# A change to a kernel

A Trainium2 kernel in raw Bass. Each change is traced through the code before it is run; then its result is given, and at the end why.

## The reference

~~~python
import numpy as np
import jax
import jax.numpy as jnp
def _softmax(x, axis=-1):
    return jax.nn.softmax(x, axis=axis)
def _gelu(x):
    return jax.nn.gelu(x, approximate=True)
def _silu(x):
    return jax.nn.silu(x)
def _sigmoid(x):
    return jax.nn.sigmoid(x)
def _layernorm(x, axis=-1, eps=1e-05):
    m = jnp.mean(x, axis=axis, keepdims=True)
    v = jnp.var(x, axis=axis, keepdims=True)
    return (x - m) / jnp.sqrt(v + eps)
def _scatter_add(tgt, idx, src, axis=0):
    return tgt.at[idx].add(src)
def _segment_sum(src, seg, n):
    return jax.ops.segment_sum(src, seg, n)
kernel_name = 'mk_rec_standalone_d1_rec_r8_3430cf'
def setup_inputs(seed: int=0):
    np.random.seed(seed)
    _w = jnp.asarray
    def _rec_inputs():
        import jax
        import jax.numpy as jnp
        _rk = jax.random.key(seed)
        r_state = -0.000928989 + 1.00043 * jax.random.normal(jax.random.fold_in(_rk, 1), (1024, 256), jnp.float32)
        r_token = jax.random.randint(jax.random.fold_in(_rk, 2), (1024,), 49, 31986, jnp.int32)
        return (r_state, r_token)
    r_state, r_token = _rec_inputs()
    def _L0_rec_setup():
        import jax, jax.numpy as jnp
        import numpy as np
        VOCAB = 4000
        HIDDEN = 256
        NLAYERS = 6
        BATCH = 512
        key = jax.random.key(seed)
        k1, k2, k3, k4 = jax.random.split(key, 4)
        state = jax.random.normal(k1, (BATCH, HIDDEN), dtype=jnp.float32)
        token = jax.random.randint(k2, (BATCH,), 0, VOCAB, dtype=jnp.int32)
        ih = jax.random.normal(k3, (NLAYERS, VOCAB, HIDDEN), dtype=jnp.float32) * 0.02
        hh = jax.random.normal(k4, (NLAYERS, HIDDEN, HIDDEN), dtype=jnp.float32) * 0.02
        return {'state': state, 'token': token, 'ih': ih, 'hh': hh}
    _L0_rec_all = _L0_rec_setup()
    _L0_rec_in = {k: v for k, v in _L0_rec_all.items() if k in ('ih', 'hh')}
    del _L0_rec_all
    return {'r_state': r_state, 'r_token': r_token, 'L0_rec_ih': _L0_rec_in['ih'], 'L0_rec_hh': _L0_rec_in['hh']}
def reference(r_state, r_token, L0_rec_ih, L0_rec_hh):
    import jax
    import jax.numpy as jnp
    def _L0_rec_ref(state, token, ih, hh):
        import jax, jax.numpy as jnp
        import numpy as np
        VOCAB = 4000
        HIDDEN = 256
        NLAYERS = 6
        BATCH = 512
        n_layers = ih.shape[0]
        for i in range(n_layers):
            gate = ih[i][token]
            state = jnp.tanh(state + jnp.matmul(state, hh[i]) * gate)
        return state
    y = _L0_rec_ref(r_state, r_token, L0_rec_ih, L0_rec_hh)
    return y
_drawn_inputs = setup_inputs
def setup_inputs(seed=0):
    import zlib
    import numpy as np
    out = dict(_drawn_inputs(seed))
    spreads = {}
    factors = {'L0_rec_ih': 3.854, 'L0_rec_hh': 3.835}
    for name, (base, spread) in spreads.items():
        noise = np.random.default_rng([zlib.crc32(name.encode()), seed]).standard_normal(out[name].shape)
        drawn = base * np.exp(spread * noise) if base else spread * noise
        out[name] = jnp.asarray(drawn.astype(out[name].dtype))
    for name, factor in factors.items():
        out[name] = (out[name] * factor).astype(out[name].dtype)
    return out
~~~

## The kernel

This version passes the check below.

~~~python
import concourse.bass as bass
from concourse import mybir
from contextlib import ExitStack
P = 128
BATCH = 1024
HIDDEN = 256
LAYERS = 6
VOCAB = 4000
KC = HIDDEN // P
QUARTERS = 4
LAST_QUARTER = QUARTERS - 1
QB = BATCH // QUARTERS
TILES = BATCH // P
TPQ = TILES // QUARTERS
PART_LAYERS = [6]
PARTS = len(PART_LAYERS)
FIRST_LAYER = [sum(PART_LAYERS[:h]) for h in range(PARTS)]
STEPS = LAYERS * QUARTERS
LAST_LAYER = STEPS - QUARTERS
WARM_UP = 12
HALF = LAYERS // 2 * HIDDEN
FIRST_HALF, SECOND_HALF = slice(0, HALF), slice(HALF, 2 * HALF)
PLAIN_TILES = [0, 1]
FILLED_TILES = list(range(2, TILES - 1))
DVE_FILLS = len(FILLED_TILES[0::2]) + 1
ACT_FILLS = len(FILLED_TILES[1::2])
DVE_LOW_STATE = [0, 1, 2, 3]
POOL_LOW_STATE = [4, 5, 6, 8, 7] + list(range(9, LAST_LAYER))
DVE_LOW_WEIGHTS = [1, 2]
POOL_LOW_WEIGHTS = {5: 3, 9: 4, 13: 5}
ROUND_BEHIND = {0: 2, 4: 3, 8: 4, 12: 5}
def recurrent_cells(nc, state_t, token, gate_rows, hh, out_t):
    f32, f32r = mybir.dt.float32, mybir.dt.float32r
    i32, u32 = mybir.dt.int32, mybir.dt.uint32
    ALU, ACT = mybir.AluOpType, mybir.ActivationFunctionType
    table = gate_rows[0]
    half_table = table.rearrange("v (h n) -> (v h) n", n=HALF)
    last_row = table[VOCAB - 1:VOCAB, :]
    state_v = state_t.rearrange("(c p) (q b) -> q p c b", p=P, q=QUARTERS)
    out_v = out_t.rearrange("(c p) (q b) -> q p c b", p=P, q=QUARTERS)
    out_tile = out_t.rearrange("(c p) (t b) -> t p c b", p=P, t=TILES)
    w_v = hh.rearrange("l (c p) n -> l p c n", p=P)
    with ExitStack() as ctx:
        def sb(name, shape, dt):
            return ctx.enter_context(nc.sbuf_tensor(name, shape, dt))
        def sem(name):
            return ctx.enter_context(nc.semaphore(name))
        def quarter_sems(name):
            return [sem(f"{name}{q}") for q in range(QUARTERS)]
        tok = sb("tok", [P, TILES], i32)
        tok_held = sb("tok_held", [P, TILES], f32)
        wrap = sb("wrap", [P, TILES], f32)
        row_of = sb("row_of", [P, TILES], i32)
        half_of = sb("half_of", [P, TILES], i32)
        gate = sb("gate", [P, TILES, LAYERS * HIDDEN], f32)
        w = sb("w", [P, LAYERS, KC, HIDDEN], f32)
        wr = sb("wr", [P, LAYERS, KC, 2, HIDDEN], f32r)
        s = sb("s", [P, QUARTERS, KC, QB], f32)
        sh = sb("sh", [P, QUARTERS, KC, QB], f32r)
        sl = sb("sl", [P, QUARTERS, KC, QB], f32r)
        pre = sb("pre", [P, QUARTERS, KC, QB], f32)
        gp = sb("gp", [P, QUARTERS, TPQ, HIDDEN], f32)
        ident = sb("ident", [P, P], f32)
        prod = [ctx.enter_context(nc.psum_tensor(f"prod{q}", [P, TPQ, HIDDEN], f32)) for q in range(QUARTERS)]
        turned = [ctx.enter_context(nc.psum_tensor(f"turned{q}", [P, KC, QB], f32)) for q in range(QUARTERS)]
        last_prod = [prod[LAST_QUARTER], prod[0]]
        last_turned = [turned[LAST_QUARTER], turned[0]]
        tok_in = sem("tok_in")
        last_in = [sem(f"last_in{i}") for i in range(2)]
        state_in = quarter_sems("state_in")
        w_in = [sem(f"w_in{l}") for l in range(LAYERS)]
        gate_in = [sem(f"gate_in{t}") for t in range(TILES)]
        plain_in = [sem(f"plain_in{t}") for t in PLAIN_TILES]
        ident_zero = sem("ident_zero")
        ident_ready = sem("ident_ready")
        index_step = sem("index_step")
        halves_ready = sem("halves_ready")
        rows_ready = sem("rows_ready")
        filled_dve = sem("filled_dve")
        filled_act = sem("filled_act")
        wh_ready = sem("wh_ready")
        wl_dve = sem("wl_dve")
        wl_pool = sem("wl_pool")
        prod_ready = quarter_sems("prod_ready")
        gated = quarter_sems("gated")
        turn_ready = quarter_sems("turn_ready")
        pre_ready = quarter_sems("pre_ready")
        sh_ready = quarter_sems("sh_ready")
        s_ready = quarter_sems("s_ready")
        sl_dve = quarter_sems("sl_dve")
        sl_pool = quarter_sems("sl_pool")
        end_prod = sem("end_prod")
        end_gated = sem("end_gated")
        end_turn = sem("end_turn")
        end_pre = sem("end_pre")
        end_s = sem("end_s")
        out_done = sem("out_done")
        def done(n):
            return n // QUARTERS + 1
        with nc.Block() as block:
            @block.sync
            def _(sp):
                def load_state(q):
                    sp.dma_start(s[:, q], state_v[q]).then_inc(state_in[q], 16)
                def load_weights(l):
                    sp.dma_start(w[:, l], w_v[l]).then_inc(w_in[l], 16)
                def load_last(i, columns):
                    sp.dma_start(gate[:, TILES - 1, columns], last_row[:, columns].to_broadcast([P, HALF])).then_inc(last_in[i], 16)
                load_state(0)
                load_weights(0)
                load_last(0, FIRST_HALF)
                load_last(1, SECOND_HALF)
                load_state(1)
                load_state(2)
                load_weights(1)
                load_state(3)
                for l in range(2, LAYERS):
                    load_weights(l)
                for q in range(QUARTERS - 1):
                    sp.wait_ge(s_ready[q], LAYERS)
                    sp.dma_start(out_v[q], s[:, q]).then_inc(out_done, 16)
                for t in range(TPQ):
                    if t == 0:
                        sp.wait_ge(s_ready[LAST_QUARTER], LAYERS)
                    else:
                        sp.wait_ge(end_s, t)
                    sp.dma_start(out_tile[LAST_QUARTER * TPQ + t],
                                 s[:, LAST_QUARTER, :, t * P:(t + 1) * P]).then_inc(out_done, 16)
                sp.wait_ge(out_done, 16 * (QUARTERS - 1 + TPQ))
            @block.gpsimd
            def _(pool):
                nc.gpsimd.memset(ident[:, :], 0.0).then_inc(ident_zero, 1)
                pool.wait_ge(ident_zero, 1)
                nc.gpsimd.affine_select(out=ident[:, :], in_=ident[:, :], compare_op=ALU.not_equal, fill=1.0,
                                        base=0, pattern=[[-1, P]], channel_multiplier=1).then_inc(ident_ready, 1)
                def gather_plain(t):
                    nc.gpsimd.indirect_dma_start(
                        gate[:, t, FIRST_HALF], None, half_table,
                        bass.IndirectOffsetOnAxis(half_of[:, t:t + 1].bitcast(u32), 0),
                    ).then_inc(plain_in[t], 16)
                def gather(t):
                    if t in FILLED_TILES:
                        i = FILLED_TILES.index(t)
                        pool.wait_ge([filled_dve, filled_act][i % 2], i // 2 + 1)
                    else:
                        pool.wait_ge(filled_dve, DVE_FILLS)
                        pool.wait_ge(filled_act, ACT_FILLS)
                    nc.gpsimd.indirect_dma_start(
                        gate[:, t], None, table,
                        bass.IndirectOffsetOnAxis(row_of[:, t:t + 1].bitcast(u32), 0),
                        bounds_check=VOCAB - 2, oob_is_err=False,
                    ).then_inc(gate_in[t], 16)
                def gather_second_half(t):
                    pool.wait_ge(filled_dve, DVE_FILLS)
                    nc.gpsimd.indirect_dma_start(
                        gate[:, t, SECOND_HALF], None, half_table,
                        bass.IndirectOffsetOnAxis(half_of[:, t:t + 1].bitcast(u32), 0),
                        element_offset=HALF, bounds_check=2 * (VOCAB - 2), oob_is_err=False,
                    ).then_inc(gate_in[t], 16)
                def low_state(n):
                    q = n % QUARTERS
                    pool.wait_ge(s_ready[q], done(n))
                    nc.gpsimd.tensor_tensor(sl[:, q], s[:, q], sh[:, q].bitcast(f32), ALU.subtract).then_inc(sl_pool[q], 1)
                def low_weights(l):
                    pool.wait_ge(wh_ready, l)
                    nc.gpsimd.tensor_tensor(wr[:, l, :, 1], w[:, l], wr[:, l, :, 0].bitcast(f32), ALU.subtract).then_inc(wl_pool, 1)
                pool.wait_ge(halves_ready, 1)
                for t in PLAIN_TILES:
                    gather_plain(t)
                pool.wait_ge(rows_ready, 1)
                for t in FILLED_TILES:
                    gather(t)
                gather(TILES - 1)
                for t in PLAIN_TILES:
                    gather_second_half(t)
                for n in POOL_LOW_STATE:
                    low_state(n)
                    if n in POOL_LOW_WEIGHTS:
                        low_weights(POOL_LOW_WEIGHTS[n])
            @block.scalar
            def _(act):
                act.dma_start(tok[:, :], token).then_inc(tok_in, 16)
                def fill(t):
                    for i in range(2):
                        act.wait_ge(last_in[i], 16)
                    nc.scalar.copy(gate[:, t], gate[:, TILES - 1]).then_inc(filled_act, 1)
                def round_weights(l):
                    act.wait_ge(w_in[l], 16)
                    nc.scalar.copy(wr[:, l, :, 0], w[:, l]).then_inc(wh_ready, 1)
                def tanh(n):
                    q = n % QUARTERS
                    act.wait_ge(pre_ready[q], done(n))
                    if n < LAST_LAYER:
                        nc.scalar.activation(sh[:, q], pre[:, q], ACT.Tanh).then_inc(sh_ready[q], 1)
                    nc.scalar.activation(s[:, q], pre[:, q], ACT.Tanh).then_inc(s_ready[q], 1)
                for t in FILLED_TILES[1::2]:
                    fill(t)
                round_weights(1)
                for n in [0, 1, 2, 4, 3, 5, 6, 8, 7] + list(range(9, STEPS - 1)):
                    tanh(n)
                    if n in ROUND_BEHIND:
                        round_weights(ROUND_BEHIND[n])
                q = LAST_QUARTER
                act.wait_ge(pre_ready[q], LAYERS)
                nc.scalar.activation(s[:, q, :, 0:P], pre[:, q, :, 0:P], ACT.Tanh).then_inc(s_ready[q], 1)
                act.wait_ge(end_pre, 1)
                nc.scalar.activation(s[:, q, :, P:QB], pre[:, q, :, P:QB], ACT.Tanh).then_inc(end_s, 1)
            @block.vector
            def _(dve):
                dve.wait_ge(tok_in, 16)
                nc.vector.tensor_scalar(tok_held[:, :], tok[:, :], -float(VOCAB), float(VOCAB - 1), ALU.max, ALU.min).then_inc(index_step, 1)
                dve.wait_ge(index_step, 1)
                nc.vector.tensor_scalar(wrap[:, :], tok_held[:, :], 0.0, 2.0 * VOCAB, ALU.is_lt, ALU.mult).then_inc(index_step, 1)
                dve.wait_ge(index_step, 2)
                nc.vector.scalar_tensor_tensor(half_of[:, :], tok_held[:, :], 2.0, wrap[:, :], ALU.mult, ALU.add).then_inc(halves_ready, 1)
                dve.wait_ge(halves_ready, 1)
                nc.vector.tensor_scalar(row_of[:, :], half_of[:, :], 0.5, None, ALU.mult).then_inc(rows_ready, 1)
                def fill(t):
                    for i in range(2):
                        dve.wait_ge(last_in[i], 16)
                    nc.vector.tensor_copy(gate[:, t], gate[:, TILES - 1]).then_inc(filled_dve, 1)
                def fill_second_halves():
                    nc.vector.tensor_copy(gate[:, 0:2, SECOND_HALF],
                                          gate[:, TILES - 1, SECOND_HALF].unsqueeze(1).to_broadcast([P, 2, HALF])).then_inc(filled_dve, 1)
                def low_weights(l):
                    dve.wait_ge(wh_ready, l)
                    nc.vector.tensor_tensor(wr[:, l, :, 1], w[:, l], wr[:, l, :, 0].bitcast(f32), ALU.subtract).then_inc(wl_dve, 1)
                def low_state(n):
                    q = n % QUARTERS
                    dve.wait_ge(s_ready[q], done(n))
                    nc.vector.tensor_tensor(sl[:, q], s[:, q], sh[:, q].bitcast(f32), ALU.subtract).then_inc(sl_dve[q], 1)
                def gates_of(n, first, count):
                    l, q = divmod(n, QUARTERS)
                    return gate[:, q * TPQ + first:q * TPQ + first + count, l * HIDDEN:(l + 1) * HIDDEN]
                def gating(n):
                    q = n % QUARTERS
                    dve.wait_ge(prod_ready[q], done(n))
                    for t in range(q * TPQ, (q + 1) * TPQ):
                        first = t in PLAIN_TILES and n // QUARTERS < LAYERS // 2
                        dve.wait_ge(plain_in[t] if first else gate_in[t], 16)
                    nc.vector.tensor_tensor(gp[:, q], prod[q][:, :, :], gates_of(n, 0, TPQ), ALU.mult).then_inc(gated[q], 1)
                def sum_up(n):
                    q = n % QUARTERS
                    dve.wait_ge(turn_ready[q], done(n))
                    nc.vector.tensor_tensor(pre[:, q], turned[q][:, :, :], s[:, q], ALU.add).then_inc(pre_ready[q], 1)
                for t in FILLED_TILES[0::2]:
                    fill(t)
                fill_second_halves()
                gating(0)
                low_weights(1)
                sum_up(0)
                gating(1)
                low_state(0)
                sum_up(1)
                gating(2)
                gating(4)
                low_state(1)
                sum_up(2)
                sum_up(4)
                gating(3)
                gating(5)
                low_state(2)
                low_weights(2)
                sum_up(3)
                gating(6)
                sum_up(5)
                low_state(3)
                sum_up(6)
                gating(8)
                sum_up(8)
                gating(7)
                sum_up(7)
                gating(9)
                for n in range(10, STEPS - 1):
                    sum_up(n - 1)
                    gating(n)
                q, n = LAST_QUARTER, STEPS - 1
                dve.wait_ge(prod_ready[q], LAYERS)
                nc.vector.tensor_tensor(gp[:, q, 0:1], last_prod[0][:, 0:1, :], gates_of(n, 0, 1), ALU.mult).then_inc(gated[q], 1)
                sum_up(n - 1)
                dve.wait_ge(end_prod, 1)
                nc.vector.tensor_tensor(gp[:, q, 1:2], last_prod[1][:, 1:2, :], gates_of(n, 1, 1), ALU.mult).then_inc(end_gated, 1)
                dve.wait_ge(turn_ready[q], LAYERS)
                nc.vector.tensor_tensor(pre[:, q, :, 0:P], last_turned[0][:, :, 0:P], s[:, q, :, 0:P], ALU.add).then_inc(pre_ready[q], 1)
                dve.wait_ge(end_turn, 1)
                nc.vector.tensor_tensor(pre[:, q, :, P:QB], last_turned[1][:, :, P:QB], s[:, q, :, P:QB], ALU.add).then_inc(end_pre, 1)
            @block.tensor
            def _(pe):
                def plain(n):
                    l, q = divmod(n, QUARTERS)
                    pe.wait_ge(w_in[l], 16)
                    pe.wait_ge(state_in[q], 16)
                    for t in range(TPQ):
                        for c in range(KC):
                            last = nc.tensor.matmul(prod[q][:, t, :], s[:, q, c, t * P:(t + 1) * P], w[:, l, c, :],
                                                    start=c == 0, stop=c == KC - 1)
                    last.then_inc(prod_ready[q], 1)
                def wait_low_weights(l):
                    if l in DVE_LOW_WEIGHTS:
                        pe.wait_ge(wl_dve, l)
                    else:
                        pe.wait_ge(wl_pool, l - len(DVE_LOW_WEIGHTS))
                def wait_low_state(n):
                    q = n % QUARTERS
                    if n in DVE_LOW_STATE:
                        pe.wait_ge(sl_dve[q], done(n))
                    else:
                        pe.wait_ge(sl_pool[q], done(n) - 1)
                def high(n, tiles, banks):
                    l, q = divmod(n, QUARTERS)
                    wait_low_weights(l)
                    pe.wait_ge(sh_ready[q], l)
                    for half in range(2):
                        for t in tiles:
                            for c in range(KC):
                                nc.tensor.matmul(banks[t][:, t, :], sh[:, q, c, t * P:(t + 1) * P], wr[:, l, c, half],
                                                 start=half == 0 and c == 0 and t == tiles[0], stop=False,
                                                 skip_group_check=True)
                def low(n, tiles, banks, ready):
                    l, q = divmod(n, QUARTERS)
                    wait_low_state(n - QUARTERS)
                    for t in tiles:
                        for c in range(KC):
                            last = nc.tensor.matmul(banks[t][:, t, :], sl[:, q, c, t * P:(t + 1) * P], wr[:, l, c, 0],
                                                    start=False, stop=c == KC - 1, skip_group_check=True)
                    last.then_inc(ready, 1)
                def turns(n, tiles, banks, ready):
                    q = n % QUARTERS
                    for t in tiles:
                        for c in range(KC):
                            last = nc.tensor.transpose(banks[t][:, c, t * P:(t + 1) * P],
                                                       gp[:, q, t, c * P:(c + 1) * P], ident[:, :])
                    last.then_inc(ready, 1)
                def turn(n):
                    q = n % QUARTERS
                    pe.wait_ge(gated[q], done(n))
                    turns(n, range(TPQ), [turned[q]] * TPQ, turn_ready[q])
                def product(n, turned_between=None):
                    q = n % QUARTERS
                    high(n, range(TPQ), [prod[q]] * TPQ)
                    if turned_between is not None:
                        turn(turned_between)
                    low(n, range(TPQ), [prod[q]] * TPQ, prod_ready[q])
                pe.wait_ge(ident_ready, 1)
                for _ in range(WARM_UP):
                    nc.tensor.transpose(turned[0][:, 0, 0:P], ident[:, :], ident[:, :])
                plain(0)
                plain(1)
                plain(2)
                turn(0)
                plain(3)
                turn(1)
                product(4)
                turn(2)
                product(5, 4)
                product(6, 3)
                turn(5)
                product(8, 6)
                product(7, 8)
                product(9, 7)
                for n in range(10, STEPS - 1):
                    product(n, n - 1)
                n, q = STEPS - 1, LAST_QUARTER
                high(n, [0], last_prod)
                low(n, [0], last_prod, prod_ready[q])
                turn(n - 1)
                pe.wait_ge(gated[0], LAYERS)
                high(n, [1], last_prod)
                low(n, [1], last_prod, end_prod)
                pe.wait_ge(gated[q], LAYERS)
                turns(n, [0], last_turned, turn_ready[q])
                pe.wait_ge(end_gated, 1)
                pe.wait_ge(pre_ready[0], LAYERS)
                turns(n, [1], last_turned, end_turn)
def kernel(r_state, r_token, L0_rec_ih, L0_rec_hh):
    import numpy as _np
    import concourse.bacc as _bacc
    from concourse import mybir as _mybir
    from concourse.bass_utils import run_bass_kernel_spmd as _run
    ih = _np.asarray(L0_rec_ih).transpose(1, 0, 2)
    arrays = {
        "state_t": _np.ascontiguousarray(_np.asarray(r_state).T),
        "token": _np.ascontiguousarray(_np.asarray(r_token).reshape(TILES, P).T),
        "hh": _np.ascontiguousarray(_np.asarray(L0_rec_hh)),
    }
    for h, l in enumerate(FIRST_LAYER):
        arrays[f"gates{h}"] = _np.ascontiguousarray(ih[:, l:l + PART_LAYERS[h]]).reshape(VOCAB, -1)
    nc = _bacc.Bacc("TRN2", target_bir_lowering=False, num_devices=1)
    dram = {n: nc.dram_tensor(f"{n}_dram", a.shape, _mybir.dt.from_np(a.dtype), kind="ExternalInput").ap() for n, a in arrays.items()}
    out_t = nc.dram_tensor("out_t_dram", (HIDDEN, BATCH), _mybir.dt.float32, kind="ExternalOutput").ap()
    recurrent_cells(nc, dram["state_t"], dram["token"], [dram[f"gates{h}"] for h in range(PARTS)], dram["hh"], out_t)
    r = _run(nc, [{f"{n}_dram": a for n, a in arrays.items()}], core_ids=[0])
    return _np.ascontiguousarray(r.results[0]["out_t_dram"].T)
~~~

## The check

Each version is built for the chip and then run in the instruction-level simulator with its race detector on. The run must end, and the outputs must be finite and agree with the reference within bounds. A version can fail by a data race, a semaphore race, a deadlock, NaN or inf, wrong values, a read of memory that it has not written, or a refusal by the build. The simulator fills memory that was never written with NaN and refuses most reads of bytes that still belong to an earlier tile. The race detector takes semaphore waits and drains, with what follows from them, as order. Queue order serves between TensorE's matmuls and transposes, except in the row-tile case below; on another engine it does not order a compute instruction's write after an earlier compute instruction's read, whatever the distance. It also counts as data races, when nothing orders them, two engines on one PSUM bank and 32-partition quadrant, reads included; two matmuls from different row tiles of one tiling mode into one bank and quadrant; and two Pool instructions in which different Q7 cores both read or both write the same 16 partitions, the cores being counted from each operand's start partition. A wait on an engine's compute instruction covers its earlier compute instructions. Most reads of SBUF or PSUM bytes last written under another tensor's name are refused, padding included.

## Change 1, to the kernel above

~~~diff
--- before.py
+++ after.py
@@ -52,6 +52,7 @@
         wrap = sb("wrap", [P, TILES], f32)
         row_of = sb("row_of", [P, TILES], i32)
         half_of = sb("half_of", [P, TILES], i32)
+        no_row = sb("no_row", [P, 1], i32)
         gate = sb("gate", [P, TILES, LAYERS * HIDDEN], f32)
         w = sb("w", [P, LAYERS, KC, HIDDEN], f32)
         wr = sb("wr", [P, LAYERS, KC, 2, HIDDEN], f32r)
@@ -70,6 +71,8 @@
         state_in = quarter_sems("state_in")
         w_in = [sem(f"w_in{l}") for l in range(LAYERS)]
         gate_in = [sem(f"gate_in{t}") for t in range(TILES)]
+        no_row_ready = sem("no_row_ready")
+        no_row_in = sem("no_row_in")
         plain_in = [sem(f"plain_in{t}") for t in PLAIN_TILES]
         ident_zero = sem("ident_zero")
         ident_ready = sem("ident_ready")
@@ -164,7 +167,13 @@
                 def low_weights(l):
                     pool.wait_ge(wh_ready, l)
                     nc.gpsimd.tensor_tensor(wr[:, l, :, 1], w[:, l], wr[:, l, :, 0].bitcast(f32), ALU.subtract).then_inc(wl_pool, 1)
+                pool.wait_ge(no_row_ready, 1)
+                nc.gpsimd.indirect_dma_start(
+                    gate[:, 0], None, table, bass.IndirectOffsetOnAxis(no_row[:, :].bitcast(u32), 0),
+                    bounds_check=VOCAB - 1, oob_is_err=False,
+                ).then_inc(no_row_in, 16)
                 pool.wait_ge(halves_ready, 1)
+                pool.wait_ge(no_row_in, 16)
                 for t in PLAIN_TILES:
                     gather_plain(t)
                 pool.wait_ge(rows_ready, 1)
@@ -207,6 +216,7 @@
                 nc.scalar.activation(s[:, q, :, P:QB], pre[:, q, :, P:QB], ACT.Tanh).then_inc(end_s, 1)
             @block.vector
             def _(dve):
+                nc.vector.memset(no_row[:, :], VOCAB).then_inc(no_row_ready, 1)
                 dve.wait_ge(tok_in, 16)
                 nc.vector.tensor_scalar(tok_held[:, :], tok[:, :], -float(VOCAB), float(VOCAB - 1), ALU.max, ALU.min).then_inc(index_step, 1)
                 dve.wait_ge(index_step, 1)
~~~

### Trace

1. Hunks in order.
   - Hunk 1 adds SBUF tensor `no_row`, `[P, 1]` i32, 4 bytes per partition.
   - Hunk 2 adds semaphores `no_row_ready` and `no_row_in`.
   - Hunk 3 adds, on Pool, a wait on `no_row_ready`, an indirect DMA into `gate[:, 0]` (all 1536 columns) with `bounds_check=VOCAB - 1`, and a wait on `no_row_in` after the wait on `halves_ready`.
   - Hunk 4 adds, first on DVE, a memset of `no_row` to 4000.

2. Are the new index bytes written before use? `nc.vector.memset(no_row[:, :], VOCAB).then_inc(no_row_ready, 1)` is the only writer and covers all 128 partitions. Pool runs `pool.wait_ge(no_row_ready, 1)` before the DMA reads `no_row[:, :].bitcast(u32)`. The memset is a legal VectorE write to SBUF, 4000 is exact in i32, and the bitcast keeps the name and 4-byte size. Nothing rewrites `no_row`, so this access closes.

3. Do the new semaphores count correctly? `no_row_ready` has one increment of 1 and a wait for 1. `no_row_in` has one DMA increment of 16 and a wait for 16. The Trainium skill's DMA page says SWDGE posts 16 completions whatever the transfer shape, and the full 16 means all data landed. A DMA whose rows are all dropped still has its completion increment attached. No other instruction increments either name.

4. Can the new waits close a cycle? The DVE memset waits for nothing. Pool then waits for `no_row_ready`, `halves_ready` and `no_row_in`. `halves_ready` follows `tok_in`, which the ACT queue's load supplies. DVE needs nothing from Pool before its fills. No cycle forms.

5. What does the new gather transfer? Each index is 4000 and the bound is 3999, so every row is out of bounds and `oob_is_err=False` drops it. Source row 4000 does not exist, but it is excluded. No value changes in `gate[:, 0]`. The destination operand is nevertheless all of `gate[:, 0]`: columns 0:1536, both halves, 6144 bytes per partition.

6. Is the first half ordered against other accesses? `gather_plain(0)` writes `gate[:, 0, FIRST_HALF]`, columns 0:768, after `pool.wait_ge(no_row_in, 16)`. The wait stands before the first trip of the loop, so that pair is ordered. Tile 1 is not touched by the new DMA. DVE `gating(0)` waits for `plain_in[0]`, which follows that Pool wait, so its read is ordered too.

7. Is the second half ordered? The other writer is `nc.vector.tensor_copy(gate[:, 0:2, SECOND_HALF], ...)` in `fill_second_halves()`, columns 768:1536 of tiles 0 and 1. `FILLED_TILES` is 2,3,4,5,6, so DVE first fills tiles 2, 4 and 6, taking `filled_dve` to 3; this copy takes it to 4. Its preceding waits are `tok_in`, `index_step` at 1 and 2, `halves_ready`, and `last_in[0]` and `last_in[1]` at 16.
   - `tok_in` comes from the ACT DMA and `last_in` from SP DMAs. `index_step` and `halves_ready` come from DVE itself.
   - None follows from `no_row_in`. The edge `no_row_ready` runs from the memset to the Pool DMA and orders only the memset first.
   - In reverse, Pool waits for `filled_dve` only in `gather`, first for 1 at tile 2, after the new DMA was issued.
   So neither the new DMA's completion precedes the DVE copy nor the copy precedes the DMA. Both name `gate[:, 0, SECOND_HALF]` as a destination.

8. Could dropping every row remove the conflict? The values would survive, since nothing is stored. The detector's treatment of rows dropped at run time is not printed, and the Trainium skill does not say. By declared access pattern, the destination is the full row slice and the two writes are unordered. Counting only rows actually moved, the pair would disappear. This leaves real uncertainty.

9. Later accesses: `gather_second_half(0)` is issued on Pool after `no_row_in` and after `filled_dve` at `DVE_FILLS` = 4, so it is ordered against both. `gating(12)`, the first of quarter 0 in the second half, waits for `gate_in[0]`, which follows them. `ident` was issued earlier on Pool and is disjoint from `no_row`. PSUM and TensorE code are unchanged.

10. Forecast: values, counts and progress look sound. The one fault is the write/write pair on `gate[:, 0, SECOND_HALF]` between the new Pool DMA and the DVE `tensor_copy`. The wait on `no_row_in` protects Pool's later work and what waits for that work, not this copy. If the detector records the declared destination, a data race is reported first; if it ignores dropped rows, the version passes. The data race is the likelier result.

Verdict before the run: it fails with a data race (chance of passing: 29 in 100).

### Result

The version failed with a data race.

~~~text
RaceCondition: Single-core race (core 0)
WRITE(gate) without proper synchronization with prior op WRITE(gate) that updates no_row_in to 16, but this WRITE only waited on no_row_in >= 0. The prior op is SDMA packets on SWDGE queue 0 (qPoolDynamic) engines 0,1,2,3,4,5,6,7,8,9,10,11,12,13,14,15 (#0 on engine 0).
Prior Instruction I-85 :  PL DMACopy out=[dt.float32@gate_set:[[12288, 128], [1, 1536]]] in=[dt.float32@gates0_dram_set:[[1536, 4000], [1, 1536]], dt.uint32@no_row_set:[[1, 128], [1, 1]], R[Pool_val_3999_83]] queue=qPoolDynamic mode=Copy oob_is_err=False cce_op=AluOpType.bypass single_packet=False ant_dge_precooked=False  update:S[no_row_in]+=16
Current Instruction I-275 : DVE TensorCopy out=[dt.float32@gate_set+768:[[12288, 128], [1536, 2], [1, 768]]] in=[dt.float32@gate_set+11520:[[12288, 128], [0, 2], [1, 768]]]  update:S[filled_dve]++1
~~~

## Trying a fix

Step 7 found this fault: I-85, the new gather, and I-275, the DVE copy at `gate` offset 768, both write, and the copy's `no_row_in` wait stands at 0 instead of 16. DVE must wait for 16 before `fill_second_halves` copies; Pool's own wait comes too late for it.

~~~diff
--- before.py
+++ after.py
@@ -231,4 +231,5 @@
                     nc.vector.tensor_copy(gate[:, t], gate[:, TILES - 1]).then_inc(filled_dve, 1)
                 def fill_second_halves():
+                    dve.wait_ge(no_row_in, 16)
                     nc.vector.tensor_copy(gate[:, 0:2, SECOND_HALF],
                                           gate[:, TILES - 1, SECOND_HALF].unsqueeze(1).to_broadcast([P, 2, HALF])).then_inc(filled_dve, 1)
~~~

The copy now follows the full completion of the dropped gather, so the two writes to the second half of tile 0 are ordered. `gather_second_half` follows the copy through `filled_dve`, and the first half already follows Pool's wait. The gather needs only the DVE memset, which stands earlier, so no cycle forms, and the count of 16 is final. The remaining risk is how the run treats a gather whose rows are all dropped. Chance of passing: 93 in 100.

The patched version passed the check.

The run confirms that the DVE wait for 16 orders the copy after the gather, and that a gather with every row dropped still completes its count in the simulator; the patched version was not run on a chip. The patch cures the fault and keeps the whole change. It gives up the overlap of the gather with the copy, tile 1's half included. "Pool's own wait comes too late for it" is false: the copy waits for no increment of Pool or its DMAs, so Pool's wait would not order it at any place.

## Why change 1 failed

The rule comes from the message: the declared destination of an indirect DMA that gathers into SBUF counts as written, although every index is 4000 against a bound of 3999. Nothing ordered that write with the DVE copy into `gate[:, 0, SECOND_HALF]`. Before the change no DMA wrote that half ahead of the copy: `gather_plain` takes `FIRST_HALF`, and `gather_second_half` waits for `filled_dve` at `DVE_FILLS`.

By the code the rows are dropped, and the passing kernel relies on dropped rows keeping their fill, so a chip would likely be unharmed; not run.

The trace in hindsight. Step 7 decided it. One phrase there is false: "Pool waits for `filled_dve` only in `gather`". `gather_second_half` also runs `pool.wait_ge(filled_dve, DVE_FILLS)`, with 4, as step 9 itself says. That wait too comes after the new DMA's issue, so the finding stands. Step 8 left open how the detector treats rows dropped at run time, and the forecast rested on a guess there. The result settles it for this DMA. Step 3 assumed that a DMA with all rows dropped completes; the patched version, in which Pool and DVE both wait for its 16, bears that out in the simulator.

To carry over. When adding an indirect DMA that gathers into SBUF and whose rows are all meant to be dropped, treat its whole declared destination as written, and check that every other read or write of any part of it, by an engine or a DMA (apart from an earlier DMA's read on the same queue and the same SDMA engines), either has finished before the DMA is issued or follows its full completion. A wait on the issuing queue orders another engine only if that engine waits for something that follows it.
